# A change to a kernel

A Trainium2 kernel in Tile. Each change is traced through the code before it is run; then its result is given, and at the end why.

## The inputs

From the reference program:

~~~python
kernel_name = 'mk_macaron_d1_jaxref_r8_c379bd'
_drawn_inputs = setup_inputs
def setup_inputs(seed: int=0):
    np.random.seed(seed)
    _w = jnp.asarray
    def _L0_attn_setup():
        import jax, jax.numpy as jnp
        import numpy as np
        import math
        DIM = 128
        NUM_HEADS = 16
        HEAD_DIM = DIM // NUM_HEADS
        MAX_BIAS = 8.0
        SCALE = HEAD_DIM ** (-0.5)
        def _alibi_slopes(n):
            def pow2(n):
                start = 2.0 ** (-2.0 ** (-(math.log2(n) - 3)))
                return [start * start ** i for i in range(n)]
            if math.log2(n).is_integer():
                return pow2(n)
            c = 2 ** math.floor(math.log2(n))
            return pow2(c) + _alibi_slopes(2 * c)[0::2][:n - c]
        def _rotate_half(t):
            t1, t2 = jnp.split(t, 2, axis=-1)
            return jnp.concatenate([-t2, t1], axis=-1)
        key = jax.random.key(seed)
        k1, k2, k3, k4 = jax.random.split(key, 4)
        B, N, C = (2, 256, DIM)
        x = jax.random.normal(k1, (B, N, C), dtype=jnp.float32)
        qkv_w = jax.random.normal(k2, (3 * C, C), dtype=jnp.float32) * C ** (-0.5)
        proj_w = jax.random.normal(k3, (C, C), dtype=jnp.float32) * C ** (-0.5)
        proj_b = jax.random.normal(k4, (C,), dtype=jnp.float32) * 0.01
        slopes = jnp.asarray(np.array(_alibi_slopes(NUM_HEADS), dtype=np.float32))
        return {'x': x, 'qkv_w': qkv_w, 'proj_w': proj_w, 'proj_b': proj_b, 'slopes': slopes}
    _L0_attn_in = _L0_attn_setup()
    def _L0_ffn_setup():
        import jax, jax.numpy as jnp
        import numpy as np
        D = 128
        F = 352
        E = 8
        TOP_K = 2
        key = jax.random.key(seed)
        ks = jax.random.split(key, 6)
        std = 0.02
        x = jax.random.normal(ks[0], (2, 256, D), dtype=jnp.float32)
        router_w = jax.random.normal(ks[1], (D, E), dtype=jnp.float32) * std
        w1 = jax.random.normal(ks[2], (E, D, F), dtype=jnp.float32) * std
        v1 = jax.random.normal(ks[3], (E, D, F), dtype=jnp.float32) * std
        w2 = jax.random.normal(ks[4], (E, F, D), dtype=jnp.float32) * std
        bias = jnp.zeros((D,), dtype=jnp.float32)
        return {'x': x, 'router_w': router_w, 'w1': w1, 'v1': v1, 'w2': w2, 'bias': bias}
    _L0_ffn_in = _L0_ffn_setup()
    _d = {'L0_attn_x': _L0_attn_in['x'], 'L0_attn_qkv_w': _L0_attn_in['qkv_w'], 'L0_attn_proj_w': _L0_attn_in['proj_w'], 'L0_attn_proj_b': _L0_attn_in['proj_b'], 'L0_attn_slopes': _L0_attn_in['slopes'], 'L0_ffn_router_w': _L0_ffn_in['router_w'], 'L0_ffn_w1': _L0_ffn_in['w1'], 'L0_ffn_v1': _L0_ffn_in['v1'], 'L0_ffn_w2': _L0_ffn_in['w2'], 'L0_ffn_bias': _L0_ffn_in['bias']}
    _x0 = _d['L0_attn_x']
    _d['L0_attn_x'] = jax.random.normal(jax.random.fold_in(jax.random.key(seed), 1), (8, 256, 128), dtype=_x0.dtype)
    del _x0
    return _d
def setup_inputs(seed=0):
    import zlib
    import numpy as np
    out = dict(_drawn_inputs(seed))
    spreads = {'L0_ffn_bias': (0.0, 0.1)}
    factors = {'L0_attn_proj_b': 5.756,
     'L0_ffn_router_w': 8.0,
     'L0_ffn_w1': 8.0,
     'L0_ffn_v1': 8.0,
     'L0_ffn_w2': 8.0}
    for name, (base, spread) in spreads.items():
        noise = np.random.default_rng([zlib.crc32(name.encode()), seed]).standard_normal(out[name].shape)
        drawn = base * np.exp(spread * noise) if base else spread * noise
        out[name] = jnp.asarray(drawn.astype(out[name].dtype))
    for name, factor in factors.items():
        out[name] = (out[name] * factor).astype(out[name].dtype)
    return out
~~~

## The kernel

This version passes the check below.

~~~python
from contextlib import ExitStack
import concourse.bass as bass
import concourse.tile as tile
from concourse import mybir
from concourse.masks import make_identity
from concourse._compat import with_exitstack
F32 = mybir.dt.float32
I32 = mybir.dt.int32
AF = mybir.ActivationFunctionType
ALU = mybir.AluOpType
AX = mybir.AxisListType
P = 128
D = 128
E = 8
F = 352
NB, SEQ = 8, 256
NBLK = 4
TT = 4
TB = TT * P
H, HD = 16, 8
LN_EPS = 1e-5
C2 = 118
WW = 2 * F + 3 * D
REG = NB * SEQ + P
NT = (2 * NB * SEQ + E * (P - 1)) // P
SPARE = NT - 2 * NB * SEQ // P
ROWS = E * REG + SPARE * P
HOP = 5
@with_exitstack
def tile_macaron(
    ctx: ExitStack,
    tc: tile.TileContext,
    x: bass.AP,
    qkv_wT: bass.AP,
    proj_wT: bass.AP,
    proj_b: bass.AP,
    slopes: bass.AP,
    router_w: bass.AP,
    w1: bass.AP,
    v1: bass.AP,
    w2: bass.AP,
    bias: bass.AP,
    rope: bass.AP,
    out: bass.AP,
):
    nc = tc.nc
    xf = x.rearrange("b (n p) d -> p (b n) d", p=P)
    of = out.rearrange("b (n p) d -> p (b n) d", p=P)
    const = ctx.enter_context(tc.tile_pool(name="const", bufs=1))
    res = ctx.enter_context(tc.tile_pool(name="res", bufs=1))
    work = ctx.enter_context(tc.tile_pool(name="work", bufs=2))
    PS = bass.MemoryType.PSUM
    ps_a = ctx.enter_context(tc.tile_pool(name="ps_a", bufs=4, space=PS))
    ps_b = ctx.enter_context(tc.tile_pool(name="ps_b", bufs=2, space=PS))
    ps_c = ctx.enter_context(tc.tile_pool(name="ps_c", bufs=2, space=PS))
    dram = ctx.enter_context(tc.tile_pool(name="dram", bufs=1, space=bass.MemoryType.DRAM))
    xs0 = []
    for b in range(NBLK):
        t = res.tile([P, TT, D], F32, tag=f"x0_{b}", name=f"x0_{b}")
        nc.sync.dma_start(t, xf[:, b * TT : (b + 1) * TT, :])
        xs0.append(t)
    rw = const.tile([P, E], F32, name="rw")
    nc.scalar.dma_start(rw, router_w)
    wall = const.tile([P, E, WW], F32, name="wall")
    hb = const.tile([P, D], F32, name="hb")
    pb = const.tile([P, D], F32, name="pb")
    sl = const.tile([P, H], F32, name="sl")
    nc.gpsimd.memset(wall[:, :, 2 * F + 2 * D :], 0.0)
    nc.scalar.dma_start(hb, bias.partition_broadcast(P))
    for e in range(E):
        nc.sync.dma_start(wall[:, e, 0:F], w1[e])
        nc.scalar.dma_start(wall[:, e, F : 2 * F], v1[e])
    for e in range(E):
        for c in range(3):
            n = min(C2, F - C2 * c)
            nc.sync.dma_start(
                wall[:n, e, 2 * F + c * D : 2 * F + (c + 1) * D], w2[e, C2 * c : C2 * c + n, :]
            )
    qkvT = const.tile([P, 3 * D], F32, name="qkvT")
    nc.sync.dma_start(qkvT, qkv_wT)
    pwT = const.tile([P, D], F32, name="pwT")
    nc.sync.dma_start(pwT, proj_wT)
    cs = const.tile([P, 2, 2, 2, HD], F32, name="cs")
    nc.sync.dma_start(cs, rope.rearrange("(n p) a b d -> p n a b d", p=P))
    nc.sync.dma_start(pb, proj_b.partition_broadcast(P))
    nc.sync.dma_start(sl, slopes.partition_broadcast(P))
    ident = const.tile([P, P], F32, name="ident")
    make_identity(nc, ident)
    half = const.tile([P, TT], F32, name="half")
    nc.vector.memset(half, -0.5)
    tri = const.tile([P, E, E], F32, name="tri")
    nc.gpsimd.memset(tri, 1.0)
    nc.gpsimd.affine_select(
        out=tri, in_=tri, compare_op=ALU.is_gt, fill=0.0, base=0,
        pattern=[[1, E], [-1, E]], channel_multiplier=0,
    )
    before = const.tile([P, P], F32, name="before")
    nc.gpsimd.memset(before, 1.0)
    nc.gpsimd.affine_select(
        out=before, in_=before, compare_op=ALU.is_gt, fill=0.0, base=0,
        pattern=[[1, P]], channel_multiplier=-1,
    )
    ones = const.tile([P, P], F32, name="ones")
    nc.gpsimd.memset(ones, 1.0)
    def counting(shape, pattern, name):
        ci = const.tile(shape, I32, name=f"{name}_i")
        nc.gpsimd.iota(ci, pattern=pattern, base=0, channel_multiplier=0)
        cf = const.tile(shape, F32, name=name)
        nc.vector.tensor_copy(cf, ci)
        return cf
    regions = counting([P, E], [[REG, E]], "regions")
    steps128 = counting([P, E, 16], [[0, E], [P, 16]], "steps128")
    tiles = counting([P, NT, E], [[1, NT], [0, E]], "tiles")
    upto = const.tile([P, E, E], F32, name="upto")
    nc.gpsimd.memset(upto, 1.0)
    nc.gpsimd.affine_select(
        out=upto, in_=upto, compare_op=ALU.is_ge, fill=0.0, base=0,
        pattern=[[1, E], [-1, E]], channel_multiplier=0,
    )
    zeros = const.tile([P, D], F32, name="zeros")
    nc.gpsimd.memset(zeros, 0.0)
    hs = []
    for i in range(3):
        t = const.tile([P, 3 * C2], F32, tag=f"h{i}", name=f"h{i}")
        nc.gpsimd.memset(t[:, F:], 0.0)
        hs.append(t)
    mask = const.tile([P, 4], F32, name="mask")
    nc.vector.tensor_reduce(
        mask, ident.rearrange("p (i j d) -> p j i d", j=4, d=HD), AX.XY, ALU.add
    )
    vpad = []
    for i in range(3):
        t = const.tile([P, 2, H, 32], F32, tag=f"vp{i}", name=f"vp{i}")
        nc.gpsimd.memset(t, 0.0)
        nc.gpsimd.memset(t[:, :, :, HD : HD + 1], 1.0)
        vpad.append(t)
    strip = SEQ + P
    alibi = const.tile([P, H, strip], F32, name="alibi")
    def build_alibi():
        di = work.tile([P, strip], I32, tag="di", name="di", bufs=1)
        nc.gpsimd.iota(di, pattern=[[1, strip]], base=-P, channel_multiplier=-1)
        df = work.tile([P, 2 * SEQ], F32, tag="qkT", name="df")[:, :strip]
        nc.vector.tensor_copy(df, di)
        nc.vector.tensor_scalar(df, df, 0.0, None, ALU.min)
        for h in range(H):
            nc.gpsimd.tensor_scalar(
                alibi[:, h, :], df, sl[:, h : h + 1], 8.0, ALU.mult, ALU.mult
            )
            yield
    def run(*gens):
        for g in gens:
            for _ in g:
                pass
    def ln_stats(xt, tag, eng):
        st = work.tile([P, TT, 6], F32, tag="st", name=f"st_{tag}")
        mv = work.tile([P, TT, 2], F32, tag="mv", name=f"mv_{tag}", bufs=4)
        for t in range(TT):
            nc.vector.bn_stats(st[:, t, :], xt[:, t, :])
        for t in range(TT):
            nc.vector.bn_aggr(mv[:, t, :], st[:, t, :])
        rs = work.tile([P, TT], F32, tag="rs", name=f"rs_{tag}", bufs=4)
        nt = work.tile([P, 2, TT], F32, tag="nt", name=f"nt_{tag}", bufs=4)
        eng.tensor_scalar(nt[:, 0], mv[:, :, 1], LN_EPS, None, ALU.add)
        nc.gpsimd.tensor_tensor(rs, nt[:, 0], half, ALU.pow)
        eng.tensor_tensor(nt[:, 1], rs, rs, ALU.mult)
        eng.tensor_tensor(nt[:, 0], nt[:, 0], nt[:, 1], ALU.mult)
        eng.tensor_scalar(nt[:, 0], nt[:, 0], -0.5, 1.5, ALU.mult, ALU.add)
        eng.tensor_tensor(rs, rs, nt[:, 0], ALU.mult)
        return mv, rs
    def ln_apply(xt, stats, xn, xnT, tag, eng):
        mv, rs = stats
        for t in range(TT):
            eng.tensor_scalar(
                xn[:, t, :], xt[:, t, :], mv[:, t, 0:1], rs[:, t : t + 1],
                ALU.subtract, ALU.mult,
            )
        yield HOP
        pt = ps_b.tile([P, TB], F32, tag="B", name=f"lnT_{tag}")
        for t in range(TT):
            nc.tensor.transpose(pt[:, t * P : (t + 1) * P], xn[:, t, :], ident)
        nc.scalar.copy(xnT, pt)
        yield HOP
    class Part:
        def __init__(self, i):
            self.i = i
            self.xs = dram.tile([ROWS, D], F32, tag=f"xs{i}", name=f"xs{i}")
            self.ys = dram.tile([NT * P, D], F32, tag=f"ys{i}", name=f"ys{i}")
            self.pick = res.tile([P, NBLK, 2, TT, E], F32, tag="pick", name=f"pick{i}")
            self.row = res.tile([P, NBLK, 2, TT], I32, tag="row", name=f"row{i}")
            self.out_row = res.tile([P, NBLK, 2, TT], I32, tag="orow", name=f"orow{i}")
            apart(
                nc.scalar.dma_start(
                    self.xs[E * REG :, :].rearrange("(n p) d -> p n d", p=P),
                    zeros.unsqueeze(1).to_broadcast([P, SPARE, D]),
                ),
                f"xs{i}",
            )
            self.next = regions
            self.table = None
    def route(part, b, xn, xnT, io, tag, eng):
        pl = ps_c.tile([P, TT, E], F32, tag="C", name=f"rl_{tag}")
        for t in range(TT):
            nc.tensor.matmul(pl[:, t, :], xnT[:, t * P : (t + 1) * P], rw, start=True, stop=True)
        mx = work.tile([P, TT], F32, tag="r_mx", name=f"r_mx_{tag}")
        sc = work.tile([P, TT, E], F32, tag="r_sc", name=f"r_sc_{tag}")
        sm = work.tile([P, TT], F32, tag="r_sm", name=f"r_sm_{tag}")
        full = [P, TT, E]
        nc.vector.tensor_reduce(mx, pl, AX.X, ALU.max)
        nc.vector.tensor_tensor(sc, pl, mx.unsqueeze(2).to_broadcast(full), ALU.subtract)
        yield 2
        nc.scalar.activation(sc, sc, AF.Exp)
        yield 2
        nc.vector.tensor_reduce(sm, sc, AX.X, ALU.add)
        nc.vector.reciprocal(sm, sm)
        eng.tensor_tensor(sc, sc, sm.unsqueeze(2).to_broadcast(full), ALU.mult)
        quad = [P, TT, E, E]
        other = sc.unsqueeze(2).to_broadcast(quad)
        own = sc.unsqueeze(3).to_broadcast(quad)
        gt = work.tile(quad, F32, tag="r_gt", name=f"r_gt_{tag}")
        eq = work.tile(quad, F32, tag="r_eq", name=f"r_eq_{tag}")
        nc.vector.tensor_tensor(gt, other, own, ALU.is_gt)
        nc.vector.tensor_tensor(eq, other, own, ALU.is_equal)
        eng.tensor_tensor(eq, eq, tri.unsqueeze(1).to_broadcast(quad), ALU.mult)
        eng.tensor_tensor(gt, gt, eq, ALU.add)
        yield HOP
        rank = work.tile(full, F32, tag="r_rank", name=f"r_rank_{tag}")
        nc.vector.tensor_reduce(rank, gt, AX.X, ALU.add)
        both = work.tile(full, F32, tag="r_both", name=f"r_both_{tag}")
        nc.vector.tensor_scalar(both, rank, 1.5, None, ALU.is_lt)
        pick = part.pick[:, b]
        for k in range(2):
            eng.tensor_scalar(pick[:, k], rank, float(k), None, ALU.is_equal)
        yield HOP
        pp = ps_c.tile([P, 2, TT, E], F32, tag="C", name=f"rp_{tag}")
        nc.tensor.matmul(pp[:, 0], before, both, start=True, stop=True)
        nc.tensor.matmul(pp[:, 1], ones, both, start=True, stop=True)
        upon = work.tile([P, TT + 1, E], F32, tag="r_upon", name=f"r_upon_{tag}", bufs=3)
        for t in range(TT):
            nc.vector.tensor_tensor(
                upon[:, t + 1], part.next if t == 0 else upon[:, t], pp[:, 1, t], ALU.add
            )
        row = work.tile(full, F32, tag="r_row", name=f"r_row_{tag}")
        nc.vector.tensor_tensor(row[:, 0], pp[:, 0, 0], part.next, ALU.add)
        nc.vector.tensor_tensor(row[:, 1:], pp[:, 0, 1:], upon[:, 1:TT], ALU.add)
        part.next = upon[:, TT]
        prod = work.tile([P, 2, TT, E], F32, tag="r_prod", name=f"r_prod_{tag}")
        pair = [P, 2, TT, E]
        eng.tensor_tensor(prod, pick, row.unsqueeze(1).to_broadcast(pair), ALU.mult)
        yield HOP
        with nc.allow_low_precision("whole numbers below 2**24"):
            nc.vector.tensor_reduce(part.row[:, b], prod, AX.X, ALU.add)
        for k in range(2):
            for t in range(TT):
                ins = nc.gpsimd.indirect_dma_start(
                    out=part.xs, in_=xn[:, t, :], in_offset=None,
                    out_offset=bass.IndirectOffsetOnAxis(ap=part.row[:, b, k, t : t + 1], axis=0),
                )
                apart(ins, f"xs{part.i}")
        prod = work.tile([P, 2, TT, E], F32, tag="r_prod", name=f"r_prodw_{tag}")
        eng.tensor_tensor(prod, pick, sc.unsqueeze(1).to_broadcast(pair), ALU.mult)
        yield HOP
        nc.vector.tensor_reduce(io["wt"], prod, AX.X, ALU.add)
        yield 1
    def apart(ins, group):
        tc.declare_no_dep(ins.ins, group=group, reason="rows of their own")
        tc.add_to_no_dep_group(group, ins.ins)
    def ffn_in(i, b):
        return dict(
            wt=res.tile([P, 2, TT], F32, tag=f"wt_{b}", name=f"wt{i}_{b}"),
            xb=res.tile([P, TT, D], F32, tag=f"xb_{b}", name=f"xb{i}_{b}"),
        )
    def ffn_prep(part, b, xt, stats, io, eng):
        i = part.i
        nc.gpsimd.tensor_tensor(
            io["xb"], xt, hb.unsqueeze(1).to_broadcast([P, TT, D]), ALU.add
        )
        xn = res.tile([P, TT, D], F32, tag=f"xn_{b}", name=f"xn{i}_{b}")
        xnT = work.tile([P, TB], F32, tag="xnT", name=f"xnT{i}_{b}")
        yield from ln_apply(xt, stats, xn, xnT, f"f{i}_{b}", eng)
        yield from route(part, b, xn, xnT, io, f"f{i}_{b}", eng)
    def make_table(part):
        i = part.i
        free = work.tile([P, E], I32, tag="t_free", name=f"t_free{i}")
        nc.vector.tensor_copy(free, part.next)
        for e in range(E):
            r = nc.sync.value_load(free[0:1, e : e + 1], min_val=0, max_val=E * REG - P)
            apart(nc.sync.dma_start(part.xs[bass.ds(r, P), :], zeros), f"xs{i}")
        cnt = work.tile([P, E], F32, tag="t_cnt", name=f"t_cnt{i}")
        nc.vector.tensor_tensor(cnt, part.next, regions, ALU.subtract)
        more = work.tile([P, E, 16], F32, tag="t_more", name=f"t_more{i}", bufs=1)
        nc.vector.tensor_tensor(
            more, cnt.unsqueeze(2).to_broadcast([P, E, 16]), steps128, ALU.is_gt
        )
        nt = work.tile([P, E], F32, tag="t_nt", name=f"t_nt{i}")
        nc.vector.tensor_reduce(nt, more, AX.X, ALU.add)
        acc = work.tile([P, E, E], F32, tag="t_acc", name=f"t_acc{i}", bufs=1)
        nc.vector.tensor_tensor(
            acc, upto, nt.unsqueeze(1).to_broadcast([P, E, E]), ALU.mult
        )
        end = work.tile([P, E], F32, tag="t_end", name=f"t_end{i}")
        nc.vector.tensor_reduce(end, acc, AX.X, ALU.add)
        past = work.tile([P, NT, E], F32, tag="t_past", name=f"t_past{i}", bufs=1)
        wide = [P, NT, E]
        nc.vector.tensor_tensor(past, tiles, end.unsqueeze(1).to_broadcast(wide), ALU.is_ge)
        eid = work.tile([P, NT], F32, tag="t_eid", name=f"t_eid{i}")
        nc.vector.tensor_reduce(eid, past, AX.X, ALU.add)
        nc.vector.tensor_tensor(past, past, nt.unsqueeze(1).to_broadcast(wide), ALU.mult)
        first = work.tile([P, NT], F32, tag="t_first", name=f"t_first{i}")
        nc.vector.tensor_reduce(first, past, AX.X, ALU.add)
        nc.vector.tensor_tensor(first, tiles[:, :, 0], first, ALU.subtract)
        nc.vector.tensor_scalar(first, first, float(P), None, ALU.mult)
        table = work.tile([P, 2, NT], I32, tag="table", name=f"table{i}")
        nc.vector.scalar_tensor_tensor(
            table[:, 0], eid, float(REG), first, ALU.mult, ALU.add
        )
        nc.vector.tensor_scalar(table[:, 1], eid, float(E - 1), float(WW), ALU.min, ALU.mult)
        part.table = table
        move = work.tile([P, E], F32, tag="t_move", name=f"t_move{i}")
        nc.vector.tensor_tensor(move, end, nt, ALU.subtract)
        nc.vector.scalar_tensor_tensor(
            move, move, float(P), regions, ALU.mult, ALU.subtract
        )
        all_ = [P, NBLK * 2 * TT, E]
        pick = part.pick.rearrange("p b k t e -> p (b k t) e")
        nc.vector.tensor_tensor(pick, pick, move.unsqueeze(1).to_broadcast(all_), ALU.mult)
        by = work.tile([P, NBLK * 2 * TT], F32, tag="t_by", name=f"t_by{i}")
        nc.vector.tensor_reduce(by, pick, AX.X, ALU.add)
        nc.vector.tensor_tensor(
            part.out_row.rearrange("p b k t -> p (b k t)"),
            part.row.rearrange("p b k t -> p (b k t)"), by, ALU.add,
        )
    def ffn(part):
        i = part.i
        make_table(part)
        flat = wall.rearrange("p e w -> p (e w)")
        xts, hts, ws = {}, {}, {}
        def load(j):
            row = nc.sync.value_load(
                part.table[0:1, 0, j : j + 1], min_val=0, max_val=ROWS - P
            )
            xr = work.tile([P, D], F32, tag="xr", name=f"xr{i}_{j}", bufs=6)
            nc.sync.dma_start(xr, part.xs[bass.ds(row, P), :])
            return xr
        xrs = {j: load(j) for j in range(4)}
        def turn_x(j):
            pt = ps_b.tile([P, P], F32, tag="B", name=f"xT{i}_{j}")
            nc.tensor.transpose(pt, xrs.pop(j), ident)
            xts[j] = work.tile([P, P], F32, tag="xT", name=f"xTs{i}_{j}", bufs=3)
            nc.scalar.copy(xts[j], pt)
            ws[j] = nc.tensor.value_load(
                part.table[0:1, 1, j : j + 1], min_val=0, max_val=(E - 1) * WW
            )
        def hidden(j):
            xT = xts.pop(j)
            pg = ps_a.tile([P, F], F32, tag="A", name=f"g{i}_{j}")
            pv = ps_a.tile([P, F], F32, tag="A", name=f"v{i}_{j}")
            nc.tensor.matmul(pg, xT, flat[:, bass.ds(ws[j], F)], start=True, stop=True)
            nc.tensor.matmul(pv, xT, flat[:, bass.ds(ws[j] + F, F)], start=True, stop=True)
            gs = work.tile([P, F], F32, tag="wide", name=f"gs{i}_{j}", bufs=8)
            nc.scalar.activation(gs, pg, AF.Gelu)
            nc.vector.tensor_tensor(hs[j % 3][:, :F], gs, pv, ALU.mult)
        def turn_h(j):
            pt = ps_b.tile([P, 3, P], F32, tag="B", name=f"hT{i}_{j}")
            for c in range(3):
                nc.tensor.transpose(pt[:C2, c, :], hs[j % 3][:, c * C2 : (c + 1) * C2], ident)
            hts[j] = work.tile([P, 3, P], F32, tag="wide", name=f"hTs{i}_{j}", bufs=8)
            nc.vector.tensor_copy(hts[j][:C2], pt[:C2])
        def second(j):
            py = ps_c.tile([P, D], F32, tag="C", name=f"y{i}_{j}")
            for c in range(3):
                nc.tensor.matmul(
                    py, hts[j][:C2, c, :], flat[:C2, bass.ds(ws[j] + 2 * F + c * D, D)],
                    start=(c == 0), stop=(c == 2),
                )
            yo = work.tile([P, D], F32, tag="yo", name=f"yo{i}_{j}", bufs=4)
            nc.scalar.activation(yo, py, AF.Copy, scale=0.5)
            nc.sync.dma_start(part.ys[j * P : (j + 1) * P, :], yo)
        for j in range(NT + 3):
            if j + 4 < NT:
                xrs[j + 4] = load(j + 4)
            if j < NT:
                turn_x(j)
            if 0 <= j - 1 < NT:
                hidden(j - 1)
            if 0 <= j - 2 < NT:
                turn_h(j - 2)
            if 0 <= j - 3 < NT:
                second(j - 3)
    def ffn_sum(part, b, io, to):
        i = part.i
        yg = [
            work.tile([P, TT, D], F32, tag="yg", name=f"yg{i}_{b}_{k}") for k in range(2)
        ]
        for t in range(TT):
            for k in range(2):
                nc.gpsimd.indirect_dma_start(
                    out=yg[k][:, t, :], out_offset=None, in_=part.ys,
                    in_offset=bass.IndirectOffsetOnAxis(ap=part.out_row[:, b, k, t : t + 1], axis=0),
                )
        yield 4 * HOP
        for t in range(TT):
            for k in range(2):
                nc.vector.scalar_tensor_tensor(
                    to[:, t, :], yg[k][:, t, :], io["wt"][:, k, t : t + 1],
                    io["xb"][:, t, :] if k == 0 else to[:, t, :], ALU.mult, ALU.add,
                )
            yield 1
    ios = [ffn_in(0, b) for b in range(NBLK)]
    nc.vector.tensor_scalar(hb, hb, 0.5, None, ALU.mult)
    part0 = Part(0)
    for b in range(NBLK):
        run(ffn_prep(part0, b, xs0[b], ln_stats(xs0[b], f"f0_{b}", nc.vector), ios[b], nc.vector))
    ffn(part0)
    run(build_alibi())
    x1b, an = {}, {}
    def post1(b, eng):
        x1 = work.tile([P, TT, D], F32, tag="x1", name=f"x1_{b}")
        yield from ffn_sum(part0, b, ios[b], x1)
        x1b[b] = res.tile([P, TT, D], F32, tag=f"xb_{b}", name=f"x1b_{b}")
        an[b] = res.tile([P, TB], F32, tag=f"xnT_{b}", name=f"anT_{b}")
        nc.gpsimd.tensor_tensor(
            x1b[b], x1, pb.unsqueeze(1).to_broadcast([P, TT, D]), ALU.add
        )
        st = ln_stats(x1, f"a_{b}", eng)
        xn = work.tile([P, TT, D], F32, tag="an", name=f"an_{b}", bufs=1)
        yield from ln_apply(x1, st, xn, an[b], f"a_{b}", eng)
    seqs = {}
    def att_prep(s):
        blk, off = s // 2, (s % 2) * SEQ
        qT = work.tile([P, 4, SEQ], F32, tag="qT", name=f"qT_{s}")
        qkT = work.tile([P, 2, SEQ], F32, tag="qkT", name=f"qkT_{s}")
        vs = vpad[s % 3]
        seqs[s] = (qT, qkT, vs)
        pads = []
        for t in range(2):
            pq = ps_c.tile([P, 3 * D], F32, tag="C", name=f"qkv_{s}_{t}")
            nc.tensor.matmul(
                pq, an[blk][:, off + t * P : off + (t + 1) * P], qkvT, start=True, stop=True
            )
            nc.scalar.copy(
                vs[:, t, :, 0:HD], pq[:, 2 * D :].rearrange("p (h d) -> p h d", d=HD)
            )
            qk = work.tile([P, 2, H, HD], F32, tag="qk", name=f"qk_{s}_{t}")
            nc.scalar.copy(qk, pq[:, : 2 * D].rearrange("p (a h d) -> p a h d", a=2, d=HD))
            t1 = work.tile([P, 2, H, HD], F32, tag="t1", name=f"t1_{s}_{t}")
            t2 = work.tile([P, 2, H, HD], F32, tag="t2", name=f"t2_{s}_{t}")
            def tab(i, d0, d1):
                return cs[:, t, i, :, d0:d1].unsqueeze(2).to_broadcast([P, 2, H, d1 - d0])
            h2 = HD // 2
            nc.gpsimd.tensor_tensor(t1, qk, tab(0, 0, HD), ALU.mult)
            nc.gpsimd.tensor_tensor(t2[:, :, :, 0:h2], qk[:, :, :, h2:HD], tab(1, 0, h2), ALU.mult)
            nc.gpsimd.tensor_tensor(t2[:, :, :, h2:HD], qk[:, :, :, 0:h2], tab(1, h2, HD), ALU.mult)
            nc.gpsimd.tensor_tensor(t1, t1, t2, ALU.add)
            pads.append(t1)
            yield HOP
        pt = ps_b.tile([P, 2, SEQ], F32, tag="B", name=f"qkT_{s}")
        for a in range(2):
            for t in range(2):
                nc.tensor.transpose(
                    pt[:, a, t * P : (t + 1) * P],
                    pads[t][:, a].rearrange("p h d -> p (h d)"), ident,
                )
        nc.scalar.copy(qkT, pt)
        for j in range(4):
            nc.gpsimd.tensor_scalar(qT[:, j, :], qkT[:, 0, :], mask[:, j : j + 1], None, ALU.mult)
        yield HOP
    sb = [ps_a.tile([P, 2, SEQ], F32, tag="A", name=f"s_{i}") for i in range(4)]
    def scores(s, j, qb):
        qT, qkT, _ = seqs[s]
        for i in range(4):
            r = slice(32 * i, 32 * i + 32)
            nc.tensor.matmul(
                sb[i][:, qb, :], qT[r, j, qb * P : (qb + 1) * P], qkT[r, 1, :],
                start=True, stop=True,
            )
    def exps(j, qb, es, least):
        for i in range(4):
            h = 4 * i + j
            nc.vector.tensor_tensor_reduce(
                out=es[i][:, qb, :], in0=sb[i][:, qb, :],
                in1=alibi[:, h, P * (1 - qb) : P * (1 - qb) + SEQ],
                scale=-1.0, scalar=3.0e38, op0=ALU.add, op1=ALU.min,
                accum_out=least[:, qb, h : h + 1],
            )
            nc.scalar.activation(
                es[i][:, qb, :], es[i][:, qb, :], AF.Exp,
                bias=least[:, qb, h : h + 1], scale=-1.0,
            )
    def turn(s, j, i, es):
        pt = ps_b.tile([P, 2, SEQ], F32, tag="B", name=f"eT_{s}_{j}_{i}")
        for kc in range(2):
            for qb in range(2):
                nc.tensor.transpose(
                    pt[:, kc, qb * P : (qb + 1) * P], es[i][:, qb, kc * P : (kc + 1) * P], ident
                )
        et = work.tile([P, 2, SEQ], F32, tag="et", name=f"et_{s}_{j}_{i}", bufs=8)
        if i % 2:
            nc.scalar.copy(et, pt)
        else:
            nc.vector.tensor_copy(et, pt)
        return et
    def values(s, j, ets):
        vs = seqs[s][2]
        po = ps_c.tile([P, SEQ], F32, tag="C", name=f"o_{s}_{j}")
        for kc in range(2):
            for i in range(4):
                nc.tensor.matmul(
                    po[32 * i : 32 * (i + 1), :], vs[:, kc, 4 * i + j, :], ets[i][:, kc, :],
                    start=(kc == 0), stop=(kc == 1),
                )
        oT = work.tile([P, SEQ], F32, tag="og", name=f"og_{s}_{j}")
        nc.scalar.copy(oT, po)
        return oT
    def normalize(s, j, oT, o):
        pt = ps_b.tile([P, 2, 4, 32], F32, tag="B", name=f"ogT_{s}_{j}")
        for qb in range(2):
            nc.tensor.transpose(
                pt[:, qb, :, :].rearrange("p i d -> p (i d)"), oT[:, qb * P : (qb + 1) * P], ident
            )
        rs = work.tile([P, 2, 4], F32, tag="ars", name=f"ars_{s}_{j}")
        nc.vector.reciprocal(rs, pt[:, :, :, HD])
        nc.vector.tensor_tensor(
            o.rearrange("p q (i j d) -> p q i j d", j=4, d=HD)[:, :, :, j, :],
            pt[:, :, :, 0:HD], rs.unsqueeze(3).to_broadcast([P, 2, 4, HD]), ALU.mult,
        )
    x2 = {}
    def att_post(s, o):
        blk, t0 = s // 2, (s % 2) * 2
        if t0 == 0:
            x2[blk] = res.tile([P, TT, D], F32, tag=f"x0_{blk}", name=f"x2_{blk}")
        pt = ps_b.tile([P, SEQ], F32, tag="B", name=f"oT_{s}")
        for qb in range(2):
            nc.tensor.transpose(pt[:, qb * P : (qb + 1) * P], o[:, qb, :], ident)
        oT = work.tile([P, SEQ], F32, tag="oT", name=f"oTs_{s}")
        nc.scalar.copy(oT, pt)
        yield HOP
        pp = ps_c.tile([P, 2, D], F32, tag="C", name=f"pr_{s}")
        for qb in range(2):
            nc.tensor.matmul(
                pp[:, qb, :], oT[:, qb * P : (qb + 1) * P], pwT, start=True, stop=True
            )
        nc.vector.tensor_tensor(
            x2[blk][:, t0 : t0 + 2, :], pp, x1b[blk][:, t0 : t0 + 2, :], ALU.add
        )
        yield 1
    ios2, part1 = [], Part(1)
    def block_post(b, eng):
        st = ln_stats(x2[b], f"f1_{b}", eng)
        ios2.append(ffn_in(1, b))
        yield HOP
        yield from ffn_prep(part1, b, x2[b], st, ios2[b], eng)
    def after(s, o):
        yield from att_post(s, o)
        if s % 2 == 1:
            b = s // 2
            yield from block_post(b, nc.gpsimd if b + 1 < NBLK else nc.vector)
    side, now = [], 0
    def add(gen, first=False):
        entry = [gen, now]
        side.insert(0 if first else len(side), entry)
        return entry
    def point(n=1):
        nonlocal now
        for _ in range(n):
            now += 1
            for entry in side:
                if entry[1] <= now:
                    w = next(entry[0], None)
                    if w is None:
                        side.remove(entry)
                    else:
                        entry[1] = now + w
                    break
    def finish(entry):
        if entry in side:
            run(entry[0])
            side.remove(entry)
    run(post1(0, nc.vector), att_prep(0))
    steps = [(s, j) for s in range(NB) for j in range(4)]
    ENG = mybir.EngineType
    os, ets, summed, es = {}, {}, {}, {}
    prep = post = None
    with tc.manual_schedule(engines={ENG.PE, ENG.DVE, ENG.Activation}):
        for n in range(len(steps) + 3):
            live = n < len(steps)
            if live:
                s, j = steps[n]
                if j == 0:
                    if prep is not None:
                        finish(prep)
                    least = work.tile([P, 2, H], F32, tag="least", name=f"least_{s}")
                    os[s] = work.tile([P, 2, D], F32, tag="o", name=f"os_{s}", bufs=3)
                    if s + 1 < NB:
                        if s % 2 == 1:
                            finish(post)
                        elif s + 2 < NB:
                            post = add(post1(s // 2 + 1, nc.gpsimd))
                        prep = add(att_prep(s + 1), first=True)
                es[n] = [
                    work.tile([P, 2, SEQ], F32, tag="wide", name=f"ex_{s}_{4 * i + j}", bufs=8)
                    for i in range(4)
                ]
            new = []
            for qb in range(2):
                if live:
                    scores(s, j, qb)
                    exps(j, qb, es[n], least)
                point()
                if n - 1 in es:
                    for i in (2 * qb, 2 * qb + 1):
                        new.append(turn(*steps[n - 1], i, es[n - 1]))
                        point()
                if qb == 0 and n - 2 in ets:
                    summed[n - 2] = values(*steps[n - 2], ets.pop(n - 2))
                    point()
            if n - 3 in summed:
                ds, dj = steps[n - 3]
                normalize(ds, dj, summed.pop(n - 3), os[ds])
                if dj == 3:
                    add(after(ds, os[ds]))
            point()
            if new:
                ets[n - 1] = new
                es.pop(n - 1)
        while side:
            point()
    ffn(part1)
    for b in range(NBLK):
        y = work.tile([P, TT, D], F32, tag="x1", name=f"y_{b}")
        run(ffn_sum(part1, b, ios2[b], y))
        nc.sync.dma_start(of[:, b * TT : (b + 1) * TT, :], y)
def _rope():
    import numpy as np
    inv = (1.0 / 10000.0 ** (np.arange(0, HD, 2, dtype=np.float32) / np.float32(HD))).astype(np.float32)
    fr = (np.arange(SEQ, dtype=np.float32)[:, None] * inv[None, :]).astype(np.float64)
    sin, cos = np.sin(fr), np.cos(fr)
    cos = np.concatenate([cos, cos], axis=1)
    sin = np.concatenate([-sin, sin], axis=1)
    scale = HD ** -0.5
    table = np.stack(
        [np.stack([cos * scale, cos], axis=1), np.stack([sin * scale, sin], axis=1)], axis=1
    )
    return np.ascontiguousarray(table.astype(np.float32))
def kernel(**inputs):
    import numpy as np
    import concourse.bacc as bacc
    from concourse.bass_utils import run_bass_kernel_spmd
    nc = bacc.Bacc("TRN2", target_bir_lowering=False, num_devices=1)
    given = {k: np.asarray(v) for k, v in inputs.items()}
    laid = {
        "x": given["L0_attn_x"],
        "qkv_wT": given["L0_attn_qkv_w"].T,
        "proj_wT": given["L0_attn_proj_w"].T,
        "proj_b": given["L0_attn_proj_b"],
        "slopes": given["L0_attn_slopes"],
        "router_w": given["L0_ffn_router_w"],
        "w1": given["L0_ffn_w1"],
        "v1": given["L0_ffn_v1"],
        "w2": given["L0_ffn_w2"],
        "bias": given["L0_ffn_bias"],
        "rope": _rope(),
    }
    arrays, args = {}, []
    for name, a in laid.items():
        a = np.ascontiguousarray(a)
        arrays[f"in_{name}_dram"] = a
        args.append(
            nc.dram_tensor(
                f"in_{name}_dram", a.shape, mybir.dt.from_np(a.dtype), kind="ExternalInput"
            ).ap()
        )
    args.append(nc.dram_tensor("out_0_dram", (NB, SEQ, D), F32, kind="ExternalOutput").ap())
    with tile.TileContext(nc) as tc:
        tile_macaron(tc, *args)
    r = run_bass_kernel_spmd(nc, [arrays], core_ids=[0])
    return r.results[0]["out_0_dram"]
~~~

## The check

Each version is built for the chip and then run in the instruction-level simulator with its race detector on. The run must end, and the outputs must be finite and agree with the reference within bounds. A version can fail by a data race, a semaphore race, a deadlock, NaN or inf, wrong values, a read of memory that it has not written, or a refusal by the build. The simulator fills memory that was never written with NaN and refuses most reads of bytes that still belong to an earlier tile. Tile gives a tile its slot at its first write; tiles of one tag take their slots in the order in which the code first writes them, while other ready work may be reordered; a deadlock over slots is found when the kernel is built.

## Change 1, to the kernel above

~~~diff
--- before.py
+++ after.py
@@ -25,6 +25,8 @@
 NT = (2 * NB * SEQ + E * (P - 1)) // P
 SPARE = NT - 2 * NB * SEQ // P
 ROWS = E * REG + SPARE * P
+RW = D + 2
+TOK = NB * SEQ
 HOP = 5
 @with_exitstack
 def tile_macaron(
@@ -119,6 +121,24 @@
     )
     zeros = const.tile([P, D], F32, name="zeros")
     nc.gpsimd.memset(zeros, 0.0)
+    away = const.tile([P, SPARE + E, 2], F32, name="away")
+    nc.gpsimd.memset(away, 0.0)
+    nc.gpsimd.iota(
+        away[:, :, 0:1].bitcast(I32), pattern=[[P, SPARE + E], [0, 1]], base=2 * TOK,
+        channel_multiplier=1,
+    )
+    blank = dram.tile([(SPARE + E) * P, RW], F32, tag="blank", name="blank")
+    to = blank.rearrange("(n p) d -> p n d", p=P)
+    nc.scalar.dma_start(to[:, :, 0:D], zeros.unsqueeze(1).to_broadcast([P, SPARE + E, D]))
+    nc.scalar.dma_start(to[:, :, D:RW], away)
+    rows = []
+    for b in range(NBLK):
+        t = const.tile([P, 2, TT, RW], F32, tag=f"rows{b}", name=f"rows{b}")
+        nc.gpsimd.iota(
+            t[:, :, :, D : D + 1].bitcast(I32), pattern=[[TOK, 2], [P, TT], [0, 1]], base=b * TB,
+            channel_multiplier=1,
+        )
+        rows.append(t)
     hs = []
     for i in range(3):
         t = const.tile([P, 3 * C2], F32, tag=f"h{i}", name=f"h{i}")
@@ -137,9 +157,9 @@
     strip = SEQ + P
     alibi = const.tile([P, H, strip], F32, name="alibi")
     def build_alibi():
-        di = work.tile([P, strip], I32, tag="di", name="di", bufs=1)
+        di = work.tile([P, 2 * SEQ], F32, tag="yg", name="di", bufs=4)[:, :strip].bitcast(I32)
         nc.gpsimd.iota(di, pattern=[[1, strip]], base=-P, channel_multiplier=-1)
-        df = work.tile([P, 2 * SEQ], F32, tag="qkT", name="df")[:, :strip]
+        df = work.tile([P, 2 * SEQ], F32, tag="yg", name="df", bufs=4)[:, :strip]
         nc.vector.tensor_copy(df, di)
         nc.vector.tensor_scalar(df, df, 0.0, None, ALU.min)
         for h in range(H):
@@ -183,21 +203,16 @@
     class Part:
         def __init__(self, i):
             self.i = i
-            self.xs = dram.tile([ROWS, D], F32, tag=f"xs{i}", name=f"xs{i}")
-            self.ys = dram.tile([NT * P, D], F32, tag=f"ys{i}", name=f"ys{i}")
-            self.pick = res.tile([P, NBLK, 2, TT, E], F32, tag="pick", name=f"pick{i}")
-            self.row = res.tile([P, NBLK, 2, TT], I32, tag="row", name=f"row{i}")
-            self.out_row = res.tile([P, NBLK, 2, TT], I32, tag="orow", name=f"orow{i}")
+            self.xs = dram.tile([ROWS, RW], F32, tag=f"xs{i}", name=f"xs{i}")
+            self.ys = dram.tile([2 * TOK + (SPARE + E) * P, D], F32, tag=f"ys{i}", name=f"ys{i}")
             apart(
-                nc.scalar.dma_start(
-                    self.xs[E * REG :, :].rearrange("(n p) d -> p n d", p=P),
-                    zeros.unsqueeze(1).to_broadcast([P, SPARE, D]),
-                ),
+                nc.scalar.dma_start(self.xs[E * REG :, :], blank[: SPARE * P, :]),
                 f"xs{i}",
             )
             self.next = regions
             self.table = None
-    def route(part, b, xn, xnT, io, tag, eng):
+            self.xb, self.sums = {}, {}
+    def route(part, b, xnT, tag, eng):
         pl = ps_c.tile([P, TT, E], F32, tag="C", name=f"rl_{tag}")
         for t in range(TT):
             nc.tensor.matmul(pl[:, t, :], xnT[:, t * P : (t + 1) * P], rw, start=True, stop=True)
@@ -213,6 +228,8 @@
         nc.vector.tensor_reduce(sm, sc, AX.X, ALU.add)
         nc.vector.reciprocal(sm, sm)
         eng.tensor_tensor(sc, sc, sm.unsqueeze(2).to_broadcast(full), ALU.mult)
+        hw = work.tile(full, F32, tag="r_hw", name=f"r_hw_{tag}")
+        eng.tensor_scalar(hw, sc, 0.5, None, ALU.mult)
         quad = [P, TT, E, E]
         other = sc.unsqueeze(2).to_broadcast(quad)
         own = sc.unsqueeze(3).to_broadcast(quad)
@@ -227,7 +244,7 @@
         nc.vector.tensor_reduce(rank, gt, AX.X, ALU.add)
         both = work.tile(full, F32, tag="r_both", name=f"r_both_{tag}")
         nc.vector.tensor_scalar(both, rank, 1.5, None, ALU.is_lt)
-        pick = part.pick[:, b]
+        pick = work.tile([P, 2, TT, E], F32, tag="r_pick", name=f"r_pick_{tag}")
         for k in range(2):
             eng.tensor_scalar(pick[:, k], rank, float(k), None, ALU.is_equal)
         yield HOP
@@ -246,45 +263,42 @@
         prod = work.tile([P, 2, TT, E], F32, tag="r_prod", name=f"r_prod_{tag}")
         pair = [P, 2, TT, E]
         eng.tensor_tensor(prod, pick, row.unsqueeze(1).to_broadcast(pair), ALU.mult)
-        yield HOP
+        prodw = work.tile([P, 2, TT, E], F32, tag="r_prodw", name=f"r_prodw_{tag}")
+        eng.tensor_tensor(prodw, pick, hw.unsqueeze(1).to_broadcast(pair), ALU.mult)
+        yield HOP
+        at = work.tile([P, 2, TT], I32, tag="r_at", name=f"r_at_{tag}")
         with nc.allow_low_precision("whole numbers below 2**24"):
-            nc.vector.tensor_reduce(part.row[:, b], prod, AX.X, ALU.add)
-        for k in range(2):
-            for t in range(TT):
+            nc.vector.tensor_reduce(at, prod, AX.X, ALU.add)
+        nc.vector.tensor_reduce(rows[b][:, :, :, D + 1], prodw, AX.X, ALU.add)
+        for t in range(TT):
+            for k in range(2):
                 ins = nc.gpsimd.indirect_dma_start(
-                    out=part.xs, in_=xn[:, t, :], in_offset=None,
-                    out_offset=bass.IndirectOffsetOnAxis(ap=part.row[:, b, k, t : t + 1], axis=0),
+                    out=part.xs, in_=rows[b][:, k, t, :], in_offset=None,
+                    out_offset=bass.IndirectOffsetOnAxis(ap=at[:, k, t : t + 1], axis=0),
                 )
                 apart(ins, f"xs{part.i}")
-        prod = work.tile([P, 2, TT, E], F32, tag="r_prod", name=f"r_prodw_{tag}")
-        eng.tensor_tensor(prod, pick, sc.unsqueeze(1).to_broadcast(pair), ALU.mult)
-        yield HOP
-        nc.vector.tensor_reduce(io["wt"], prod, AX.X, ALU.add)
         yield 1
     def apart(ins, group):
         tc.declare_no_dep(ins.ins, group=group, reason="rows of their own")
         tc.add_to_no_dep_group(group, ins.ins)
-    def ffn_in(i, b):
-        return dict(
-            wt=res.tile([P, 2, TT], F32, tag=f"wt_{b}", name=f"wt{i}_{b}"),
-            xb=res.tile([P, TT, D], F32, tag=f"xb_{b}", name=f"xb{i}_{b}"),
-        )
-    def ffn_prep(part, b, xt, stats, io, eng):
+    def ffn_prep(part, b, xt, stats, eng):
         i = part.i
-        nc.gpsimd.tensor_tensor(
-            io["xb"], xt, hb.unsqueeze(1).to_broadcast([P, TT, D]), ALU.add
-        )
-        xn = res.tile([P, TT, D], F32, tag=f"xn_{b}", name=f"xn{i}_{b}")
+        xb = res.tile([P, TT, D], F32, tag=f"xb_{b}", name=f"xb{i}_{b}")
+        part.xb[b] = xb
+        nc.gpsimd.tensor_tensor(xb, xt, hb.unsqueeze(1).to_broadcast([P, TT, D]), ALU.add)
         xnT = work.tile([P, TB], F32, tag="xnT", name=f"xnT{i}_{b}")
+        xn = rows[b][:, 0, :, 0:D]
         yield from ln_apply(xt, stats, xn, xnT, f"f{i}_{b}", eng)
-        yield from route(part, b, xn, xnT, io, f"f{i}_{b}", eng)
+        nc.scalar.copy(rows[b][:, 1, :, 0:D], xn)
+        yield from route(part, b, xnT, f"f{i}_{b}", eng)
     def make_table(part):
         i = part.i
         free = work.tile([P, E], I32, tag="t_free", name=f"t_free{i}")
         nc.vector.tensor_copy(free, part.next)
         for e in range(E):
             r = nc.sync.value_load(free[0:1, e : e + 1], min_val=0, max_val=E * REG - P)
-            apart(nc.sync.dma_start(part.xs[bass.ds(r, P), :], zeros), f"xs{i}")
+            own = blank[(SPARE + e) * P : (SPARE + e + 1) * P, :]
+            apart(nc.sync.dma_start(part.xs[bass.ds(r, P), :], own), f"xs{i}")
         cnt = work.tile([P, E], F32, tag="t_cnt", name=f"t_cnt{i}")
         nc.vector.tensor_tensor(cnt, part.next, regions, ALU.subtract)
         more = work.tile([P, E, 16], F32, tag="t_more", name=f"t_more{i}", bufs=1)
@@ -315,20 +329,6 @@
         )
         nc.vector.tensor_scalar(table[:, 1], eid, float(E - 1), float(WW), ALU.min, ALU.mult)
         part.table = table
-        move = work.tile([P, E], F32, tag="t_move", name=f"t_move{i}")
-        nc.vector.tensor_tensor(move, end, nt, ALU.subtract)
-        nc.vector.scalar_tensor_tensor(
-            move, move, float(P), regions, ALU.mult, ALU.subtract
-        )
-        all_ = [P, NBLK * 2 * TT, E]
-        pick = part.pick.rearrange("p b k t e -> p (b k t) e")
-        nc.vector.tensor_tensor(pick, pick, move.unsqueeze(1).to_broadcast(all_), ALU.mult)
-        by = work.tile([P, NBLK * 2 * TT], F32, tag="t_by", name=f"t_by{i}")
-        nc.vector.tensor_reduce(by, pick, AX.X, ALU.add)
-        nc.vector.tensor_tensor(
-            part.out_row.rearrange("p b k t -> p (b k t)"),
-            part.row.rearrange("p b k t -> p (b k t)"), by, ALU.add,
-        )
     def ffn(part):
         i = part.i
         make_table(part)
@@ -338,13 +338,13 @@
             row = nc.sync.value_load(
                 part.table[0:1, 0, j : j + 1], min_val=0, max_val=ROWS - P
             )
-            xr = work.tile([P, D], F32, tag="xr", name=f"xr{i}_{j}", bufs=6)
+            xr = work.tile([P, RW], F32, tag="xr", name=f"xr{i}_{j}", bufs=10)
             nc.sync.dma_start(xr, part.xs[bass.ds(row, P), :])
             return xr
         xrs = {j: load(j) for j in range(4)}
         def turn_x(j):
             pt = ps_b.tile([P, P], F32, tag="B", name=f"xT{i}_{j}")
-            nc.tensor.transpose(pt, xrs.pop(j), ident)
+            nc.tensor.transpose(pt, xrs[j][:, 0:D], ident)
             xts[j] = work.tile([P, P], F32, tag="xT", name=f"xTs{i}_{j}", bufs=3)
             nc.scalar.copy(xts[j], pt)
             ws[j] = nc.tensor.value_load(
@@ -373,8 +373,13 @@
                     start=(c == 0), stop=(c == 2),
                 )
             yo = work.tile([P, D], F32, tag="yo", name=f"yo{i}_{j}", bufs=4)
-            nc.scalar.activation(yo, py, AF.Copy, scale=0.5)
-            nc.sync.dma_start(part.ys[j * P : (j + 1) * P, :], yo)
+            xr = xrs.pop(j)
+            nc.scalar.activation(yo, py, AF.Copy, scale=xr[:, D + 1 : D + 2])
+            ins = nc.gpsimd.indirect_dma_start(
+                out=part.ys, in_=yo, in_offset=None,
+                out_offset=bass.IndirectOffsetOnAxis(ap=xr[:, D : D + 1].bitcast(I32), axis=0),
+            )
+            apart(ins, f"ys{i}")
         for j in range(NT + 3):
             if j + 4 < NT:
                 xrs[j + 4] = load(j + 4)
@@ -386,51 +391,45 @@
                 turn_h(j - 2)
             if 0 <= j - 3 < NT:
                 second(j - 3)
-    def ffn_sum(part, b, io, to):
+    def ffn_sum(part, b):
         i = part.i
-        yg = [
-            work.tile([P, TT, D], F32, tag="yg", name=f"yg{i}_{b}_{k}") for k in range(2)
-        ]
-        for t in range(TT):
-            for k in range(2):
-                nc.gpsimd.indirect_dma_start(
-                    out=yg[k][:, t, :], out_offset=None, in_=part.ys,
-                    in_offset=bass.IndirectOffsetOnAxis(ap=part.out_row[:, b, k, t : t + 1], axis=0),
-                )
-        yield 4 * HOP
-        for t in range(TT):
-            for k in range(2):
-                nc.vector.scalar_tensor_tensor(
-                    to[:, t, :], yg[k][:, t, :], io["wt"][:, k, t : t + 1],
-                    io["xb"][:, t, :] if k == 0 else to[:, t, :], ALU.mult, ALU.add,
-                )
-            yield 1
-    ios = [ffn_in(0, b) for b in range(NBLK)]
+        yg = []
+        for k in range(2):
+            t = work.tile([P, TT, D], F32, tag="yg", name=f"yg{i}_{b}_{k}", bufs=4)
+            n = TOK * k + TB * b
+            eng = nc.scalar if k else nc.sync
+            eng.dma_start(t, part.ys[n : n + TB, :].rearrange("(t p) d -> p t d", p=P))
+            yg.append(t)
+        yield HOP
+        nc.vector.tensor_tensor(yg[0], yg[0], part.xb[b], ALU.add)
+        nc.vector.tensor_tensor(yg[0], yg[0], yg[1], ALU.add)
+        part.sums[b] = yg[0]
+        yield 1
     nc.vector.tensor_scalar(hb, hb, 0.5, None, ALU.mult)
     part0 = Part(0)
     for b in range(NBLK):
-        run(ffn_prep(part0, b, xs0[b], ln_stats(xs0[b], f"f0_{b}", nc.vector), ios[b], nc.vector))
+        run(ffn_prep(part0, b, xs0[b], ln_stats(xs0[b], f"f0_{b}", nc.vector), nc.vector))
     ffn(part0)
     run(build_alibi())
     x1b, an = {}, {}
     def post1(b, eng):
-        x1 = work.tile([P, TT, D], F32, tag="x1", name=f"x1_{b}")
-        yield from ffn_sum(part0, b, ios[b], x1)
+        yield from ffn_sum(part0, b)
+        x1 = part0.sums[b]
         x1b[b] = res.tile([P, TT, D], F32, tag=f"xb_{b}", name=f"x1b_{b}")
-        an[b] = res.tile([P, TB], F32, tag=f"xnT_{b}", name=f"anT_{b}")
+        an[b] = work.tile([P, TB], F32, tag="anT", name=f"anT_{b}")
         nc.gpsimd.tensor_tensor(
             x1b[b], x1, pb.unsqueeze(1).to_broadcast([P, TT, D]), ALU.add
         )
         st = ln_stats(x1, f"a_{b}", eng)
-        xn = work.tile([P, TT, D], F32, tag="an", name=f"an_{b}", bufs=1)
+        xn = work.tile([P, TT, D], F32, tag="xnT", name=f"an_{b}")
         yield from ln_apply(x1, st, xn, an[b], f"a_{b}", eng)
     seqs = {}
     def att_prep(s):
         blk, off = s // 2, (s % 2) * SEQ
         qT = work.tile([P, 4, SEQ], F32, tag="qT", name=f"qT_{s}")
-        qkT = work.tile([P, 2, SEQ], F32, tag="qkT", name=f"qkT_{s}")
+        kT = work.tile([P, SEQ], F32, tag="kT", name=f"kT_{s}")
         vs = vpad[s % 3]
-        seqs[s] = (qT, qkT, vs)
+        seqs[s] = (qT, kT, vs)
         pads = []
         for t in range(2):
             pq = ps_c.tile([P, 3 * D], F32, tag="C", name=f"qkv_{s}_{t}")
@@ -460,17 +459,17 @@
                     pt[:, a, t * P : (t + 1) * P],
                     pads[t][:, a].rearrange("p h d -> p (h d)"), ident,
                 )
-        nc.scalar.copy(qkT, pt)
+        nc.scalar.copy(kT, pt[:, 1, :])
         for j in range(4):
-            nc.gpsimd.tensor_scalar(qT[:, j, :], qkT[:, 0, :], mask[:, j : j + 1], None, ALU.mult)
+            nc.scalar.activation(qT[:, j, :], pt[:, 0, :], AF.Copy, scale=mask[:, j : j + 1])
         yield HOP
     sb = [ps_a.tile([P, 2, SEQ], F32, tag="A", name=f"s_{i}") for i in range(4)]
     def scores(s, j, qb):
-        qT, qkT, _ = seqs[s]
+        qT, kT, _ = seqs[s]
         for i in range(4):
             r = slice(32 * i, 32 * i + 32)
             nc.tensor.matmul(
-                sb[i][:, qb, :], qT[r, j, qb * P : (qb + 1) * P], qkT[r, 1, :],
+                sb[i][:, qb, :], qT[r, j, qb * P : (qb + 1) * P], kT[r, :],
                 start=True, stop=True,
             )
     def exps(j, qb, es, least):
@@ -543,12 +542,11 @@
             x2[blk][:, t0 : t0 + 2, :], pp, x1b[blk][:, t0 : t0 + 2, :], ALU.add
         )
         yield 1
-    ios2, part1 = [], Part(1)
+    part1 = Part(1)
     def block_post(b, eng):
         st = ln_stats(x2[b], f"f1_{b}", eng)
-        ios2.append(ffn_in(1, b))
-        yield HOP
-        yield from ffn_prep(part1, b, x2[b], st, ios2[b], eng)
+        yield HOP
+        yield from ffn_prep(part1, b, x2[b], st, eng)
     def after(s, o):
         yield from att_post(s, o)
         if s % 2 == 1:
@@ -626,9 +624,8 @@
             point()
     ffn(part1)
     for b in range(NBLK):
-        y = work.tile([P, TT, D], F32, tag="x1", name=f"y_{b}")
-        run(ffn_sum(part1, b, ios2[b], y))
-        nc.sync.dma_start(of[:, b * TT : (b + 1) * TT, :], y)
+        run(ffn_sum(part1, b))
+        nc.sync.dma_start(of[:, b * TT : (b + 1) * TT, :], part1.sums[b])
 def _rope():
     import numpy as np
     inv = (1.0 / 10000.0 ** (np.arange(0, HD, 2, dtype=np.float32) / np.float32(HD))).astype(np.float32)
~~~

### Trace

1. The hunks in order.
 - Constants: `RW = D + 2` = 130, `TOK` = 2048.
 - Consts: `away` [P,15,2], DRAM `blank` [1920,130], four `rows{b}` [P,2,4,130].
 - `build_alibi`: `di` and `df` move to tag `yg`, bufs=4.
 - `Part`: `xs` rows of 130, `ys` of 4096+1920 = 6016 rows, spare rows copied from `blank`; `pick`, `row`, `out_row` go.
 - `route`: `r_hw`, `r_pick`, `r_prodw`, `r_at`; scatters send `rows[b]`.
 - `ffn_prep`: `xn` is a view of `rows[b]`, with an ACT copy to the k=1 half. `make_table`: `own` pads.
 - `ffn`: `xr` [P,130] bufs=10; a weight scale; a scatter into `ys`.
 - `ffn_sum`: plain loads. `post1`: `anT` in work, `an` on tag `xnT`.
 - `att_prep`: `kT`, with `qT` written by ACT from PSUM. The final loop stores `sums`.

2. Does every live row carry the right id? The iota gives `base=b*TB` + 2048k + 128t + p. First: b=0, k=0, t=0, p=0 gives 0. Middle: b=2, k=1, t=1, p=5 gives 1024+2048+128+5 = 3205. Last: 1536+2048+384+127 = 4095. `ffn_sum` reads `part.ys[n : n + TB, :]` with n = 2048k+512b, as `(t p)`; k=1, b=2, t=1, p=5 is row 3072+133 = 3205. Each id of 0..4095 is made once, and each (token, k) is scattered to one `xs` row by `at`, so all rows read are written.

3. Do padding rows collide in `ys`? `away` holds 4096 + 128n + p, n = 0..14, and `blank` row r holds id 4096+r, up to 6015, the last row of `ys`. Expert e's pads come from blank rows (7+e)*128 onward, spare tiles from rows 0..895. NT = (4096+1016)//128 = 39 and SPARE = 7. A count of 130 in an expert reads two tiles, rows 0..255, of which 130..255 lie inside the 128 pads written at 130..257. With count 2048 the pads end at 2175, inside REG = 2176. A spare tile j has eid 8 and row 8*REG + 128*(j - total), at most seven. All ids in one scatter are unique, as the Trainium skill's page on DMA demands, and unique across the unordered scatters too.

4. Do integer bits survive? The ids are written through `.bitcast(I32)` on four-byte elements, then travel in F32-to-F32 DMAs: `away` to `blank`, `blank` to `xs`, `rows` to `xs`, `xs` to `xr`. No engine computes on column D: `turn_x` takes `[:, 0:D]`, the ACT copy takes 0:D, the scale takes D+1. The offset read is again bitcast. No cast occurs.

5. Is any byte of `rows`, `blank` or `xr` read unwritten? In `rows[b]`, k=0 columns 0:D come from `ln_apply`, k=1 from `nc.scalar.copy(rows[b][:, 1, :, 0:D], xn)`, column D from iota, D+1 from the reduce of `prodw`. All precede the scatters. `blank` columns 0:D come from `zeros`, the last two from `away`, itself memset first. Pad weight 0.0 on a finite `py` gives 0.

6. Does `apart` remove an ordering that matters? The `ys{i}` group holds only the scatters, which write disjoint rows; the loads in `ffn_sum` are outside it and so wait for all of them. The `xs{i}` members read `blank` and `rows`, whose writers are outside the group. Part 1 rewrites `rows[b]` with `ln_apply`, the ACT copy and the reduce, none a member, so they wait for part 0's scatters. Closed by the group argument being given only to scatters and pad DMAs.

7. Arithmetic. Before: 0.5*py*w. Now: py*(0.5*w), `hw` being `sc*0.5`. `xb` still is x + 0.5*bias, and the two adds give the same sum. The removed `move`/`by` arithmetic served `out_row`, which no one reads now. `pick` no longer has to survive to the table.

8. `xr` slots: iteration j loads j+4 and `second(j-3)` pops j-3, so 8 tiles live (j-3..j+4) against 10. At j=0, loads 0..4. At the last trip, j=41, tile 38 is popped. No cycle. `ws[j]` was already kept to `second`.

9. `yg` slots: `di`, `df`, then two per block. Block 0 takes slots 3 and 4, block 1 those of `di` and `df`, whose readers are the alibi ops before. Block 2 takes block 0's; the readers of `sums[0]` (the gpsimd add, bn_stats, `ln_apply`) are traced before post1(2), since `run(post1(0, nc.vector), att_prep(0))` ends post1(0) before the step loop adds another. In manual order the ACT-issued DMA waits only for earlier work. In the final loop each block's store frees its slot, with four slots against two per block.

10. Tag `xnT`, bufs=2, now shared by `an_b` and `xnT1_b`. Could three be live at once? post1(2) starts at n=8; `after(1, ...)` is added when n-3=7, n=10, so one of each may overlap: two tiles. `an` dies at its transposes, `xnT` at the router matmuls, within a few HOPs; the next block's `ffn_prep` comes 8 steps later. post1(2) was finished at s=3 and post1(3) starts at s=4. Two slots suffice.

11. `anT`, bufs=2: an[2] takes an[0]'s slot; an[0]'s last reader is att_prep(1), finished before s=1. an[3] takes an[1]'s, last read by att_prep(3), finished before s=3, while post1(3) starts at s=4. Tag `xb_b` passes xb0, x1b, xb1: xb0 is last read by the DVE add in `ffn_sum`, before x1b is written; x1b by `att_post`, before `ffn_prep`.

12. New operands: `nc.scalar.activation(qT..., pt[:, 0, :], AF.Copy, scale=mask[:, j:j+1])` reads PSUM on ScalarE, which may, with a per-partition scale that the skill's ScalarE page lists as an SBUF pointer operand. `scale=xr[:, D+1:D+2]` is the same kind. GpSimd loses its `qT` work and touches no PSUM. `kT[r, :]` starts at the same partition as `qT[r, ...]`.

13. Space, in bytes per partition, tiles padded to 32.
 - Const: 85632 before, plus `away` 128 and `rows` 4*4160 = 16640, gives 102400.
 - Res: `x0` 8192 + `xb` 8192 = 16384.
 - Work: `yg` 8192, stats 576, `xnT` 4096, router tiles 7584, table tiles 3552, `xr` 5440, `xT` 1536, `wide` 16384, `yo` 2048, `anT` 4096, `qT` 8192, `kT` 2048, `qk`/`t1`/`t2` 6144, `least` 256, `o` 3072, `et` 16384, `og` 2048, `ars` 64, `oT` 2048: total 93760.
 - Sum 212544. The SBUF page's 224 less 16 KiB is about 208 KiB, so a few hundred bytes remain. The same count for the earlier version gives 211712. It fits, narrowly; a few small builder constants could still be held in those bytes, though that is not printed.

14. Weighing. Ids, pads, slots, groups and operands all close. The riskiest new access is the unordered scatter into `ys` by ids carried as bits in `xr`; it closes on `base=2 * TOK` with a separate `own` block per expert. The remaining doubt is the narrow space margin, then scheduling on the shared tags. The forecast is a pass.

Verdict before the run: it passes the check (chance of passing: 80 in 100).

### Result

The version passed the check. It also gave the right result on a Trainium2 chip.

## Why change 1 passed

A near version failed with a data race:

~~~text
RaceCondition: Single-core race (core 0)
WRITE(ys0_200) without proper synchronization with prior op WRITE(ys0_200) that updates DMASW2_49 to 144, but this WRITE only waited on DMASW2_49 >= 128. Both are SDMA packets (numbered per (queue, engine) ring, over the whole run, in the order their producers registered them): prior is packet #66 on SWDGE queue 0 (qPoolDynamic) engine 5; current is packet #67 on SWDGE queue 0 (qPoolDynamic) engine 0: different SDMA engines of one queue, and nothing but a waited semaphore orders packets across engines. Remedy: wait the earlier DMA's semaphore before issuing the later one, or keep every packet  [cut]
[cut]
~~~

From that version to this one:

~~~diff
--- before.py
+++ after.py
@@ -120,9 +120,16 @@
         pattern=[[1, E], [-1, E]], channel_multiplier=0,
     )
-    blank = const.tile([P, RW], F32, name="blank")
-    nc.gpsimd.memset(blank, 0.0)
+    zeros = const.tile([P, D], F32, name="zeros")
+    nc.gpsimd.memset(zeros, 0.0)
+    away = const.tile([P, SPARE + E, 2], F32, name="away")
+    nc.gpsimd.memset(away, 0.0)
     nc.gpsimd.iota(
-        blank[:, D : D + 1].bitcast(I32), pattern=[[0, 1]], base=2 * TOK, channel_multiplier=1
+        away[:, :, 0:1].bitcast(I32), pattern=[[P, SPARE + E], [0, 1]], base=2 * TOK,
+        channel_multiplier=1,
     )
+    blank = dram.tile([(SPARE + E) * P, RW], F32, tag="blank", name="blank")
+    to = blank.rearrange("(n p) d -> p n d", p=P)
+    nc.scalar.dma_start(to[:, :, 0:D], zeros.unsqueeze(1).to_broadcast([P, SPARE + E, D]))
+    nc.scalar.dma_start(to[:, :, D:RW], away)
     rows = []
     for b in range(NBLK):
@@ -198,10 +205,7 @@
             self.i = i
             self.xs = dram.tile([ROWS, RW], F32, tag=f"xs{i}", name=f"xs{i}")
-            self.ys = dram.tile([2 * TOK + P, D], F32, tag=f"ys{i}", name=f"ys{i}")
+            self.ys = dram.tile([2 * TOK + (SPARE + E) * P, D], F32, tag=f"ys{i}", name=f"ys{i}")
             apart(
-                nc.scalar.dma_start(
-                    self.xs[E * REG :, :].rearrange("(n p) d -> p n d", p=P),
-                    blank.unsqueeze(1).to_broadcast([P, SPARE, RW]),
-                ),
+                nc.scalar.dma_start(self.xs[E * REG :, :], blank[: SPARE * P, :]),
                 f"xs{i}",
             )
@@ -294,5 +298,6 @@
         for e in range(E):
             r = nc.sync.value_load(free[0:1, e : e + 1], min_val=0, max_val=E * REG - P)
-            apart(nc.sync.dma_start(part.xs[bass.ds(r, P), :], blank), f"xs{i}")
+            own = blank[(SPARE + e) * P : (SPARE + e + 1) * P, :]
+            apart(nc.sync.dma_start(part.xs[bass.ds(r, P), :], own), f"xs{i}")
         cnt = work.tile([P, E], F32, tag="t_cnt", name=f"t_cnt{i}")
         nc.vector.tensor_tensor(cnt, part.next, regions, ALU.subtract)
~~~

The place most likely to break is the set of scatters into `ys`. `apart(ins, f"ys{i}")` takes away the dependencies between them, so no two may name the same row unless something else orders them. Real ids are 0..4095, one for each token and choice. Padding ids come from `pattern=[[P, SPARE + E], [0, 1]], base=2 * TOK`, which fills 15 blocks with 4096..6015. Spare tiles take blocks 0..6, and expert e takes block 7+e through `own = blank[(SPARE + e) * P : (SPARE + e + 1) * P, :]`. `ys` has 6016 rows.

The near version had a single 128-row `blank`, with ids 4096..4223, behind every expert and every spare tile. Ids were distinct inside one scatter but repeated between scatters. The message reports two writes of `ys0_200` by SDMA packets on engines 5 and 0, the later having waited only for `DMASW2_49 >= 128` where the prior raises it to 144. It names no tiles; two tiles that share padding ids are the likely pair.

The deciding rule is in the message and on the skill's DMA page: only a waited semaphore orders packets across engines. In the near version the collided rows were never read and received py times weight 0.0, so harm on a chip is unlikely (not run).

The trace in hindsight. The forecast was right. Step 3 decided it, with step 6: fifteen padding blocks, 4096..6015, keep the missing order between the `ys` scatters harmless. The totals in step 13 recount to 212544 now and 211712 before, and a few hundred bytes remain below about 208 KiB. The build's acceptance settles that space doubt. Step 6 rested on the builder's treatment of no-dep groups, whose code is left out; the clean race report bears it out for this run. Steps 9 to 11 on shared slots are likewise borne out by a build without deadlock.

To carry over. When scatters are exempted from ordering against each other, enumerate every destination id, padding and spare rows included, and check that ids are unique across all scatters of the group, even for rows that nothing reads.
